# A change to a kernel

A Trainium2 kernel in raw Bass. Each change is traced through the code before it is run; then its result is given, and at the end why.

## The inputs

From the reference program:

~~~python
kernel_name = 'mk_gnn_ffn_d4_gnn_r32_2f7deb'
~~~

The reference program's inputs, by name, type and shape:

~~~text
x: float32 [625, 256]
src: int32 [10000]
dst: int32 [10000]
edge_type_2: int32 [10000]
L0_gnn_W_l: float32 [256, 256]
L0_gnn_W_r: float32 [256, 256]
L0_gnn_b_r: float32 [256]
L0_ffn_ln1_w: float32 [256]
L0_ffn_ln2_w: float32 [256]
L0_ffn_wq: float32 [256, 256]
L0_ffn_wk: float32 [128, 256]
L0_ffn_wv: float32 [128, 256]
L0_ffn_wo: float32 [256, 256]
L0_ffn_router_w: float32 [8, 256]
L0_ffn_w1: float32 [8, 682, 256]
L0_ffn_w2: float32 [8, 256, 682]
L0_ffn_w3: float32 [8, 682, 256]
L1_gnn_W_rel: float32 [2, 256, 256]
L1_gnn_b_rel: float32 [2, 256]
L1_gnn_W_ih: float32 [1024, 256]
L1_gnn_b_ih: float32 [1024]
L1_gnn_b_hh: float32 [1024]
L1_gnn_W1: float32 [128, 256]
L1_gnn_b1: float32 [128]
L1_gnn_W2: float32 [128, 128]
L1_gnn_b2: float32 [128]
L1_gnn_W3: float32 [256, 128]
L1_gnn_b3: float32 [256]
L1_ffn_gamma: float32 [256]
L1_ffn_beta: float32 [256]
L1_ffn_Wr: float32 [256, 8]
L1_ffn_br: float32 [8]
L1_ffn_W1: float32 [8, 256, 512]
L1_ffn_b1: float32 [8, 512]
L1_ffn_W2: float32 [8, 512, 256]
L1_ffn_b2: float32 [8, 256]
L2_gnn_W_u: float32 [8, 256]
L2_gnn_b_u: float32 [8]
L2_gnn_W_v: float32 [8, 256]
L2_ffn_router_w: float32 [8, 256]
L2_ffn_w1: float32 [8, 256, 256]
L2_ffn_b1: float32 [8, 256]
L2_ffn_w2: float32 [8, 256, 256]
L2_ffn_b2: float32 [8, 256]
L3_gnn_dWl1: float32 [3, 256, 256]
L3_gnn_dWr1: float32 [3, 256, 256]
L3_gnn_db1: float32 [3, 256]
L3_gnn_dWl2: float32 [3, 256, 256]
L3_gnn_dWr2: float32 [3, 256, 256]
L3_gnn_db2: float32 [3, 256]
L3_gnn_pool_w: float32 [3, 256]
L3_gnn_uWl1: float32 [2, 256, 256]
L3_gnn_uWr1: float32 [2, 256, 256]
L3_gnn_ub1: float32 [2, 256]
L3_gnn_uWl2: float32 [2, 256, 256]
L3_gnn_uWr2: float32 [2, 256, 256]
L3_gnn_ub2: float32 [2, 256]
L3_ffn_W1: float32 [256, 1024]
L3_ffn_b1: float32 [1024]
L3_ffn_Wg: float32 [1024, 8]
L3_ffn_bg: float32 [8]
L3_ffn_Wd: float32 [8, 1024, 256]
L3_ffn_bd: float32 [8, 256]
~~~

## The kernel

This version passes the check below. Parts that the changes do not touch are left out, as marked.

~~~python
from contextlib import ExitStack
import numpy as np
import concourse.bass as bass
from concourse import mybir
F32 = mybir.dt.float32
BF16 = mybir.dt.bfloat16
F16 = mybir.dt.float16
I32 = mybir.dt.int32
ALU = mybir.AluOpType
ACT = mybir.ActivationFunctionType
AX = mybir.AxisListType
N = 625
D = 256
E = 10000
TP = 125
NT = N // TP
KD = D // 128
# ... lines 18 to 24 left out
ET = E // TP
GE = 4
NG = ET // GE
HALVES = ((0, 375), (375, 250))
HALF_TILES = ((0, 3), (3, 5))
LEVELS = (625, 313, 157, 79)
SLOTS = 128
# ... lines 32 to 54 left out
def tiles(n):
    return [(t, t * TP, min(TP, n - t * TP)) for t in range(-(-n // TP))]
class Fields:
    def __init__(self, *fields):
        self.at, self.size = {}, 0
# ... lines 60 to 65 left out
CONST = Fields(("ident", 128), ("ones", 128), ("iota", 626), ("cos", NT * 64), ("sin", NT * 64),
               ("causal", TP), ("before", TP), ("before8", 64), ("groups", 2 * NG), ("cummean", 3 * 313))
ROWS = Fields(("l0_b_r", D), ("l1_b_rel", 2 * D), ("l1_b3", D))
ROWS3 = Fields(*[(f"l3_db{k}_{i}", D) for i in range(3) for k in (1, 2)],
              *[(f"l3_ub{k}_{i}", D) for i in range(2) for k in (1, 2)])
COLS = Fields(("ln1_w", KD), ("ln2_w", KD), ("b_rel", 2 * KD), ("b_ih", 6), ("b_hh", 6), ("g_b1", 1), ("g_b2", 1),
              ("gamma", KD), ("beta", KD), ("l3_b1", 8), ("b_u", 1), ("l1_br", 1), ("l3_bg", 1))
W0 = Fields(("wl", KD * D), ("wr", KD * D), ("wqkv", KD * 512), ("wo", KD * D), ("router", KD * NX))
W1 = Fields(("w_rel", 2 * KD * D), ("w_ih", KD * 768), ("w1", KD * 128), ("w2", 128), ("w3", D))
WR = Fields(("l1", KD * NX), ("l2", KD * NX), ("l3", 8 * NX), ("wu", KD * NX), ("wv", KD * NX))
WG = Fields(*[(f"d{m}{k}_{i}", KD * D) for i in range(3) for k in (1, 2) for m in "lr"],
            *[(f"u{m}{k}_{i}", KD * D) for i in range(2) for k in (1, 2) for m in "lr"])
SLOT0 = KD * (2 * FULL0 + TAIL0) + M0 * D
def build(nc, io, out):
    with ExitStack() as ctx:
        def sb(name, shape, dt=F32):
            return ctx.enter_context(nc.sbuf_tensor(name, shape, dt))
        def sem(name):
            return ctx.enter_context(nc.semaphore(name))
        const = sb("const", [128, CONST.size])
        rows = sb("rows", [128, ROWS.size])
        cols = sb("cols", [128, COLS.size])
        w0 = sb("w0", [128, max(W0.size, KD * 1024)])
        w1 = sb("w1", [128, W1.size])
        rows3 = w1[:, 0:ROWS3.size]
        wr = sb("wr", [128, WR.size])
        b2s = sb("b2s", [NX, 3 * D])
        poolw = sb("poolw", [128, 3 * D])
        X = sb("X", [TP, NT, D])
        XN = sb("XN", [TP, NT, D])
        XWE = sb("XWE", [TP, NT, D + 1])
        ROOT = sb("ROOT", [TP, NT, D])
        XT = sb("XT", [128, KD, N])
        ST = sb("ST", [128, KD, N])
        AT = sb("AT", [TP, NT, N])
        MB = sb("MB", [128, NT * N])
        arena = sb("arena", [128, max(2 * NT * N, WG.size)])
        ring = sb("ring", [128, 2, SLOT0])
        HT = sb("HT", [128, 8 * N])
        col = sb("col", [TP, 256])
        gate = sb("gate", [TP, 6, NT, NX])
        comb = sb("comb", [TP, NT, NX])
        combT = sb("combT", [NX, N])
        silu = sb("silu", [128, 2, 375])
# ... lines 110 to 116 stand in the diff
            sem(x) for x in ("power_set", "cell_in", "tanh_in", "tanh_in_read", "tanh_out"))
        A0T = arena[0:TP, 0:NT * N].rearrange("p (t n) -> p t n", t=NT)
        A1T = arena[0:TP, NT * N:2 * NT * N].rearrange("p (t n) -> p t n", t=NT)
        AR = (A0T, A1T)
        PS = ctx.enter_context(nc.psum_tensor("PS", [128, 8, 512], F32))
        PF = PS[:, :, :].rearrange("p b n -> p (b n)")
        ident = CONST(const, "ident")
# ... lines 124 to 131 stand in the diff
        dve_full, dve_free = sem("dve_full"), sem("dve_free")
# ... lines 133 to 145 stand in the diff
        hid_full, hid_free, y_full, y_used = ({L: sem(f"{x}{L}") for L in (2,)}
                                              for x in ("hid_full", "hid_free", "y_full", "y_used"))
        silu_ready = sem("silu_ready")
# ... lines 149 to 170 left out
        rows_in, x_biased, skip_biased = sem("rows_in"), sem("x_biased"), sem("skip_biased")
# ... lines 172 to 175 left out
        def view(tensor, at, parts, *shape):
            size = int(np.prod(shape))
            v = tensor[0:parts, at:at + size]
            if len(shape) == 2:
                v = v.rearrange("p (a b) -> p a b", a=shape[0])
            if len(shape) == 3:
                v = v.rearrange("p (a b c) -> p a b c", a=shape[0], b=shape[1])
# ... lines 183 to 195 stand in the diff
        qk = view(MB, 0, TP, NT, 384)
        vv = view(MB, NT * 384, TP, NT, 128)
        rope = view(ROOT[:, :, :].rearrange("p t n -> p (t n)"), 0, TP, 2, 384)
        ahead_mask = scratch[:, 0:N]
        msg = (XWE, ROOT)
        lstm = view(HT, 0, 128, 6, N)
        XH = view(HT, 0, TP, NT, NX * 33)
        larger = view(HT, NT * NX * 33, TP, 2, N)
# ... lines 204 to 213 left out
        shift = [view(col, 200 + 16 * j, TP, 2, NT) for j in range(2)]
# ... lines 215 to 217 left out
        XL = {1: view(MB, 0, TP, 3, D), 2: view(MB, 768, TP, 2, D), 3: view(MB, 1280, TP, 1, D)}
# ... lines 219 to 222 left out
        ADJ = {1: view(HT, 2 * NT * 313, TP, 3, 313), 2: view(HT, (2 * NT + 3) * 313, TP, 2, 157)}
# ... lines 224 to 306 left out
        def _(pe):
# ... lines 308 to 313 left out
            def dve_bank():
                if n["v"] >= 4:
                    pe.wait_ge(dve_free, n["v"] - 3)
                n["v"] += 1
                return 4 + (n["v"] - 1) % 4
            def emptied():
                pe.wait_ge(act_free, n["a"])
                pe.wait_ge(dve_free, n["v"])
# ... lines 322 to 324 left out
            def transposes(src, rows_=N, wait=True, busy=0):
                ts = tiles(rows_)
                for part in (ts[:4], ts[4:]):
# ... lines 328 to 332 left out
                    for t, c0, c in part:
                        if wait:
                            n["xn"] += 1
                            pe.wait_ge(xn_ready, n["xn"])
                        mm = [pe.transpose(PS[:, banks[k], c0 - part[0][1]:c0 - part[0][1] + c],
                                           src[0:c, t, k * 128:(k + 1) * 128], ident[0:c, 0:c]) for k in range(KD)]
                    mm[0].then_inc(dve_full, 1)
                    mm[1].then_inc(act_full, 1)
            def root_tile(bank, src_t, wr_, c0, c):
                for k in range(KD):
# ... lines 343 to 354 stand in the diff
                                       start=(s == 0), stop=(s == len(ts) - 1))
                    mm.then_inc(dve_full, 1)
            def sage(src_t, adj, wl, wr_, rows_):
                for t, c0, c in tiles(rows_):
                    root_tile(act_bank(), src_t, wl, c0, c).then_inc(act_full, 1)
                for t, c0, c in tiles(rows_):
                    root_tile(dve_bank(), src_t, wr_, c0, c).then_inc(dve_full, 1)
                sage_sums(adj, rows_)
            def logits(src_t, w, kk):
# ... lines 364 to 368 left out
                mm.then_inc(dve_full, 1)
# ... lines 370 to 381 left out
            def bias2(which):
                pe.wait_ge(comb_ready, which)
                for part in (range(4), range(4, 5)):
# ... lines 385 to 388 left out
                    mm.then_inc(act_full, 1)
                pe.wait_ge(act_free, n["a"])
                if which == 2:
                    pe.wait_ge(y_used[2], 5 + NX * NT)
                for t in range(NT):
                    bank = dve_bank()
                    pe.matmul(PS[0:TP, bank, 0:D], combT[:, t * TP:(t + 1) * TP], b2s[:, (which - 1) * D:which * D],
                              start=True, stop=True).then_inc(dve_full, 1)
            def y_out(L, i, b, hid, w2, blocks, h_tiles):
                for t in h_tiles:
                    if t % 2 == 0:
                        pe.wait_ge(y_used[L], i * 10 + (5 * b + min(t + 2, NT)))
                    for k in range(blocks):
                        mm = pe.matmul(PS[0:TP, 5 + t // 2, (t % 2) * D:(t % 2 + 1) * D],
                                       hid[:, k, t * TP:(t + 1) * TP], w2[:, k, :],
# ... lines 404 to 460 stand in the diff
                wqkv = wv(w0, W0, "wqkv", KD)
                for t, c0, c in tiles(N):
                    bank = dve_bank()
                    for k in range(KD):
                        mm = pe.matmul(PS[0:c, bank, :], XT[:, k, c0:c0 + c], wqkv[:, k, :],
                                       start=(k == 0), stop=(k == KD - 1))
                    mm.then_inc(dve_full, 1)
                for t, c0, c in tiles(N):
# ... lines 469 to 475 left out
                    mm.then_inc(dve_full, 1)
# ... lines 477 to 490 left out
                def turn(s):
# ... lines 492 to 496 left out
                    for kb in range(t + 1):
                        bank, at = (4 + j, kb * 128) if kb < 4 else (7, j * 128)
# ... lines 499 to 900 left out
            def layer3_moe():
# ... lines 902 to 949 left out
                    down(i)
                pe.wait_ge(ys_taken[3], BLOCKS[3])
# ... lines 952 to 958 stand in the diff
            layer1_moe()
            layer2_gnn()
# ... lines 961 to 964 left out
        def _(dve):
            n = {"v": 0, "chain": 0, "norm": 0}
            def link(ins):
                n["chain"] += 1
                ins.then_inc(chain, 1)
                dve.wait_ge(chain, n["chain"])
            def taken(ins):
                ins.then_inc(dve_free, 1)
            def bank():
                n["v"] += 1
                dve.wait_ge(dve_full, n["v"])
                return 4 + (n["v"] - 1) % 4
            def own_banks():
                dve.wait_ge(dve_free, n["v"])
            def rstd(power_base):
                n["norm"] += 1
                power_base.then_inc(var_ready, 1)
                dve.wait_ge(rstd_ready, n["norm"])
            def turned(pt):
                return PF[0:TP, pt * 512:pt * 512 + NT * 128].rearrange("p (k n) -> p k n", k=NT)[:, :, 0:TP]
            stats = col[:, 32:32 + NT * 6].rearrange("p (t s) -> p t s", t=NT)
# ... lines 986 to 994 left out
            def layer_norm(src, dst, signal, measured=False, times=1.0, plus=1e-5):
# ... lines 996 to 1031 left out
            def take_transposes(dst, rows_=N, scale=None, bias=None):
                ts = tiles(rows_)
                for part in (ts[:4], ts[4:]):
                    if not part:
                        continue
                    c0, c1 = part[0][1], part[-1][1] + part[-1][2]
                    b = bank()
                    if scale is None:
                        taken(dve.tensor_copy(dst[:, 0, c0:c1], PS[:, b, 0:c1 - c0]))
                    elif bias is None:
                        taken(dve.tensor_scalar(dst[:, 0, c0:c1], PS[:, b, 0:c1 - c0], scale[:, 0:1], None, ALU.mult))
                    else:
                        taken(dve.tensor_scalar(dst[:, 0, c0:c1], PS[:, b, 0:c1 - c0], scale[:, 0:1], bias[:, 0:1],
                                                ALU.mult, ALU.add))
            def take_projected(rows_):
                for t, c0, c in tiles(rows_):
                    b = bank()
                    taken(dve.tensor_copy(XWE[0:c, t, 0:D], PS[0:c, b, 0:D]))
# ... lines 1050 to 1055 left out
            def sage(rows_, level, first, finish):
                ts = tiles(rows_)
                rd = 80 + 8 * level
                for t, c0, c in ts:
                    b = bank()
                    if first:
                        link(dve.tensor_scalar(col[0:c, 120 + t:121 + t], PS[0:c, b, D:D + 1], 1.0, None, ALU.max))
                        link(dve.reciprocal(col[0:c, rd + t:rd + t + 1], col[0:c, 120 + t:121 + t]))
                    ins = dve.scalar_tensor_tensor(ROOT[0:c, t, :], PS[0:c, b, 0:D], col[0:c, rd + t:rd + t + 1],
                                                   ROOT[0:c, t, :], ALU.mult, ALU.add)
                    taken(ins)
                    own_banks()
                    finish(t, c)
# ... lines 1069 to 1074 left out
            def chained():
                dve.wait_ge(chain, n["chain"])
# ... lines 1077 to 1249 left out
            def experts(L):
                with dve.Fori(0, NX // 2) as i:
                    for b in range(2):
                        add_expert(L, i, b, range(NT))
# ... lines 1254 to 1341 stand in the diff
                layer_and_rms_norm()
                take_transposes(XT, scale=COLS(cols, "ln1_w"))
                cos = CONST(const, "cos", TP).rearrange("p (t n) -> p t n", t=NT)
                sin = CONST(const, "sin", TP).rearrange("p (t n) -> p t n", t=NT)
                for t in range(NT):
                    b = bank()
                    src = PS[0:TP, b, 0:384].rearrange("p (h n) -> p h n", h=6)
# ... lines 1349 to 1510 left out
                def shifts(h, t0, t1):
                    j = h % 2
                    link(dve.scalar_tensor_tensor(bent[j][:, t0:t1], umax[j][:, t0:t1], -0.2, v08[:, t0:t1, h],
                                                  ALU.mult, ALU.add))
                    link(dve.scalar_tensor_tensor(shift[j][:, 0, t0:t1], umax[j][:, t0:t1], -1.0, bent[j][:, t0:t1],
                                                  ALU.mult, ALU.min))
                    dve.tensor_tensor(shift[j][:, 1, t0:t1], shift[j][:, 0, t0:t1], v08[:, t0:t1, h],
                                      ALU.subtract).then_inc(shift_ready, 1)
# ... lines 1519 to 1640 left out
                        dve.tensor_scalar(PT[0:c, t, 0:kept], CONST(const, "iota", TP)[0:c, 0:kept], own, None,
                                          ALU.is_equal).then_inc(perm_ready, 1)
# ... lines 1643 to 1668 left out
            def layer3_moe():
# ... lines 1670 to 1686 left out
                for t in range(NT):
                    b = bank()
                    taken(dve.tensor_tensor(X[:, t, :], X[:, t, :], PS[0:TP, b, 0:D], ALU.add))
                own_banks()
                mix_rows(3)
            def own_norm():
# ... lines 1693 to 1699 stand in the diff
            layer1_moe()
            layer2_gnn()
# ... lines 1702 to 1705 left out
        def _(act):
# ... lines 1707 to 1709 left out
            def bank():
                n["a"] += 1
                act.wait_ge(act_full, n["a"])
                return (n["a"] - 1) % 4
            def take_transposes(dst, rows_=N, scale=None, bias=None):
                ts = tiles(rows_)
                for part in (ts[:4], ts[4:]):
                    if not part:
                        continue
                    c0, c1 = part[0][1], part[-1][1] + part[-1][2]
                    b = bank()
                    act.activation(dst[:, 1, c0:c1], PS[:, b, 0:c1 - c0], ACT.Identity,
                                   scale=1.0 if scale is None else scale[:, 1:2],
                                   bias=0.0 if bias is None else bias[:, 1:2]).then_inc(act_free, 1)
            def take_projected(rows_):
                for t, c0, c in tiles(rows_):
                    b = bank()
                    act.activation(XWE[0:c, t, 0:D], PS[0:c, b, 0:D], ACT.Copy).then_inc(act_free, 1)
            def feature_major(m_blocks, func, dst, bias):
                for m in range(m_blocks):
                    for c0, c in HALVES:
                        b = bank()
                        act.activation(dst(m)[:, c0:c0 + c], PS[:, b, 0:c], func, bias=bias(m)).then_inc(act_free, 1)
            def take_logits(name):
                for c0, c in HALVES:
                    b = bank()
                    act.activation(combT[:, c0:c0 + c], PS[0:NX, b, 0:c], ACT.Identity,
                                   bias=COLS(cols, name, NX)).then_inc(act_free, 1)
            def gating(L):
# ... lines 1739 to 1753 stand in the diff
                rsum = col[:, 164:166]
                rinv = col[:, 166:168]
                def weigh(s):
# ... lines 1757 to 1761 left out
                    act.activation(probs[:, j, 0:keys], PF[0:TP, j * 1024:j * 1024 + keys], ACT.Exp,
                                   bias=nmx[:, j:j + 1], scale=0.125, accum_out=rsum[:, j:j + 1]).then_inc(probs_ready, 1)
                def normalise(s):
# ... lines 1765 to 1767 left out
                    act.activation(probs[:, j, 0:keys], probs[:, j, 0:keys], ACT.Identity,
                                   scale=rinv[:, j:j + 1]).then_inc(scaled_ready, 1)
# ... lines 1770 to 1943 left out
            def layer3_moe():
# ... lines 1945 to 1957 left out
                for i in range(BLOCKS[3]):
# ... lines 1959 to 1961 left out
                    act.activation(xs[3][i % 2][:, 0:4, :], PS[:, 2 * (i % 2), :].rearrange("p (m n) -> p m n", m=4),
                                   ACT.Copy).then_inc(left_taken, 1)
                turn_comb()
            edges()
            act.wait_ge(small_in, 16 * 5)
# ... lines 1967 to 1975 left out
        def _(pool):
            pool.memset(power[:, :], -0.5).then_inc(power_set, 1)
            pool.wait_ge(power_set, 1)
            def rstd(j):
                pool.wait_ge(var_ready, j + 1)
                pool.tensor_tensor(col[:, 8:8 + NT], col[:, 0:NT], power[:, :], ALU.pow).then_inc(rstd_ready, 1)
            def bias_to_x(bias, normed):
# ... lines 1983 to 1990 stand in the diff
            pool.iota(number_i[:, 1:1 + MOST], [[SLOTS, MOST]], base=2 * N + 2 * NT,
# ... lines 1992 to 1997 stand in the diff
                               ALU.pow).then_inc(rstd_ready, 1)
            rstd(2)
# ... lines 2000 to 2028 left out
            pool.wait_ge(small_in, 16 * 5)
            pool.memset(wuv, 0.0).then_inc(wuv_ready, 1)
            pool.wait_ge(wuv_ready, 1)
            for at, name in ((0, "wu"), (32, "wv")):
                pool.tensor_copy(wuv[:, :, at:at + NX], wv(wr, WR, name, KD)).then_inc(wuv_ready, 1)
            for j in range(5, 9):
                rstd(j)
            pool.wait_ge(gnn3_in, 96)
            bias_to_x(ROWS3(rows3, "l3_ub2_0", TP), 8 * NT)
            for i in range(2):
                pool.wait_ge(perm_ready, pooled_tiles[i])
                for t, c0, c in tiles(LEVELS[i]):
                    pool.wait_ge(skip_ready, NT * i + t + 1)
                    pool.tensor_tensor(SKIP[i][0:c, t, :], SKIP[i][0:c, t, :],
                                       ROWS3(rows3, f"l3_ub1_{i}", TP)[0:c, :], ALU.add).then_inc(skip_biased, 1)
            rstd(9)
# ... lines 2045 to 2057 stand in the diff
            br = COLS.at["l1_br"][0]
            sp.dma_start(route[:, 304:304 + NX], io["cols"][0:NX, br:br + 1].rearrange("e o -> o e").broadcast_to([128, NX]),
                         allow_slow_non_contiguous=True).then_inc(router_in, 16)
            sp.dma_start(poolw[:, :], io["poolw"].broadcast_to([128, 3 * D])).then_inc(small_in, 16)
            def gnn3_part(j):
                part = WG.size // 5
                if j < 5:
                    sp.dma_start(arena[:, j * part:(j + 1) * part],
                                 io["gnn3"][:, j * part:(j + 1) * part]).then_inc(gnn3_in, 16)
                else:
                    sp.dma_start(rows3, io["rows3"].broadcast_to([128, ROWS3.size])).then_inc(gnn3_in, 16)
            def experts(L, size):
# ... lines 2070 to 2075 left out
                sp.wait_ge(act_free, hidden_turned["uv"])
# ... lines 2077 to 2186 left out
    put("iota", np.tile(np.arange(626), (128, 1)))
# ... lines 2188 to 2199 left out
    put("groups", np.tile(np.concatenate([NG - g, g + 1]), (128, 1)))
# ... lines 2201 to 2259 left out
    arrays, io = {}, {}
    for name, v in host.items():
        arrays[f"in_{name}"] = np.ascontiguousarray(v)
        io[name] = nc.dram_tensor(f"in_{name}", v.shape, mybir.dt.from_np(v.dtype), kind="ExternalInput").ap()
# ... lines 2264 to 2266 left out
~~~

## The check

Each version is built for the chip and then run in the instruction-level simulator with its race detector on. The run must end, and the outputs must be finite and agree with the reference within bounds. A version can fail by a data race, a semaphore race, a deadlock, NaN or inf, wrong values, a read of memory that it has not written, or a refusal by the build. The simulator fills memory that was never written with NaN and refuses most reads of bytes that still belong to an earlier tile.

## Change 1, to the kernel above

~~~diff
--- before.py
+++ after.py
@@ -110,7 +110,11 @@
         zeros = sb("zeros", [1, 512], BF16)
         bsum = sb("bsum", [128, 6])
         ranges = sb("ranges", [1, 3 * NT], I32)
-        inside_ready, ranges_ready = sem("inside_ready"), sem("ranges_ready")
+        inside_ready, counted, ranges_ready = sem("inside_ready"), sem("counted"), sem("ranges_ready")
+        patterns_out, patterns_ready, groups_in, tables_in = (
+            sem(x) for x in ("patterns_out", "patterns_ready", "groups_in", "tables_in"))
+        src_in, dst_in, means_ready, var_taken, root_added = (
+            sem(x) for x in ("src_in", "dst_in", "means_ready", "var_taken", "root_added"))
         power = sb("power", [TP, NT])
         scratch = sb("scratch", [TP, 2 * NT * NX * NX])
         power_set, cell_in, tanh_in, tanh_in_read, tanh_out = (
@@ -124,8 +128,8 @@
         ones = CONST(const, "ones")
         def wv(tensor, fields, name, k):
             return fields(tensor, name).rearrange("p (k n) -> p k n", k=k)
-        const_in, w0_in, x_in, edges_in, small_in, gnn3_in, w1_3_in = (
-            sem(n) for n in ("const_in", "w0_in", "x_in", "edges_in", "small_in", "gnn3_in", "w1_3_in"))
+        const_in, w0_in, x_in, type_in, small_in, gnn3_in, w1_3_in = (
+            sem(n) for n in ("const_in", "w0_in", "x_in", "type_in", "small_in", "gnn3_in", "w1_3_in"))
         slot_in = [sem(f"slot_in{b}") for b in range(2)]
         out_done = sem("out_done")
         act_full, act_free = sem("act_full"), sem("act_free")
@@ -133,13 +137,12 @@
         chain = sem("chain")
         onehots, edge_mm = sem("onehots"), sem("edge_mm")
         adj_full, adj_copied, adj_copied_act = sem("adj_full"), sem("adj_copied"), sem("adj_copied_act")
+        assert GE * NG == ET
         var_ready, rstd_ready = sem("var_ready"), sem("rstd_ready")
         xn_ready = sem("xn_ready")
         gnn_weights_used = sem("gnn_weights_used")
         layer_done = sem("layer_done")
         zeros_ready, at_ready, rope_ready = sem("zeros_ready"), sem("at_ready"), sem("rope_ready")
-        root_full = sem("root_full")
-        root_ready = sem("root_ready")
         scores_full, nmax_ready, probs_ready = sem("scores_full"), sem("nmax_ready"), sem("probs_ready")
         pt_full, pt_copied, y_out_full, y_taken = (sem(x) for x in ("pt_full", "pt_copied", "y_out_full", "y_taken"))
         logit_ready, exp_ready, comb_ready = sem("logit_ready"), sem("exp_ready"), sem("comb_ready")
@@ -183,13 +186,20 @@
             return v
         gate64 = view(scratch, 0, TP, 2, NT, NX * NX)
         nodes = view(MB, 0, TP, 3 * ET).bitcast(I32).rearrange("p (a e) -> p a e", a=3)
-        nodef = view(MB, 3 * ET, TP, 3, ET)
+        srcf = view(MB, 3 * ET, TP, ET)
+        keyf = view(MB, 4 * ET, TP, ET)
+        dstf = view(MB, 5 * ET, TP, ET)
         iota16 = view(MB, 6 * ET, TP, 313).bitcast(F16)
+        target16 = view(MB, 6 * ET + 313, TP, NT * TP).bitcast(F16).rearrange("p (d c) -> p d c", d=NT)
         src_hot = HT[0:TP, 0:GE * 313].bitcast(BF16).rearrange("p (q n) -> p q n", q=GE)
         dst_hot = HT[0:TP, GE * 313:GE * (313 + TP)].bitcast(BF16).rearrange("p (q n) -> p q n", q=GE)
-        inside = view(HT, 2000, TP, NT, ET)
-        local = view(HT, 2400, TP, NT, ET)
-        work = HT[0:1, 2800:2800 + 3 * NT * NG + 4 * NT]
+        inside = HT[0:TP, 1760:1760 + NT * ET // 2].bitcast(BF16).rearrange("p (d e) -> p d e", d=NT)
+        inside_flat = inside.rearrange("p d e -> p (d e)")
+        above = HT[0:TP, 1960:1960 + (NT + 1) * ET // 2].bitcast(BF16).rearrange("p (d e) -> p d e", d=NT + 1)
+        numbers = view(HT, 2200, TP, 626 + 2 * NT * TP).bitcast(I32)
+        sums = view(HT, 2200, TP, NT - 1, D + 1)
+        work = HT[0:1, 4100:4100 + 3 * NT * NG + 4 * NT]
+        AB = arena[0:TP, 0:2 * NT * N].rearrange("p (r t n) -> p r t n", r=2, t=NT)
         qkT = view(HT, 0, 128, 3, N)
         probs = view(HT, 3 * N, TP, 2, N)
         pT = [view(HT, 5 * N, TP, NT, 2 * TP), view(ST[:, :, :].rearrange("p k n -> p (k n)"), 0, TP, NT, 2 * TP)]
@@ -343,12 +353,10 @@
                     mm = pe.matmul(PS[0:c, bank, 0:D], src_t[:, k, c0:c0 + c], wr_[:, k, :],
                                    start=(k == 0), stop=(k == KD - 1))
                 return mm
-            def sage_sums(adj, rows_, adj_tiles=False):
+            def sage_sums(adj, rows_):
                 ts = tiles(rows_)
                 emptied()
                 for t, c0, c in ts:
-                    if adj_tiles:
-                        pe.wait_ge(at_ready, t + 1)
                     bank = dve_bank()
                     for s, s0, sc in ts:
                         mm = pe.matmul(PS[0:c, bank, 0:D + 1], adj[0:sc, s, c0:c0 + c], XWE[0:sc, s, :],
@@ -404,57 +412,82 @@
                                        start=(k == 0), stop=(k == blocks - 1))
                     mm.then_inc(y_full[L], 1)
             def edges():
-                pe.wait_ge(const_in, 16)
-                pe.wait_ge(inside_ready, NT)
-                for d in range(NT):
-                    mm = pe.matmul(PS[0:1, 7, d * ET:(d + 1) * ET], ones[0:TP, 0:1], inside[:, d, :],
-                                   start=True, stop=True)
-                mm.then_inc(dve_full, 4)
-                n["v"] = 4
-                transposes(XN)
-                pe.wait_ge(w0_in, 16)
-                emptied()
-                for t, c0, c in tiles(N):
-                    root_tile(dve_bank(), XT, wv(w0, W0, "wl", KD), c0, c).then_inc(dve_full, 1)
-                emptied()
-                pe.wait_ge(ranges_ready, 1)
-                for d in range(NT):
+                pe.wait_ge(inside_ready, 2)
+                mm = pe.matmul(PS[0:1, 7, 0:NT * ET], above[:, 0, 0:1], inside_flat, start=True, stop=True)
+                mm.then_inc(dve_full, 7)
+                n["v"] = 7
+                for _ in range(24):
+                    pe.matmul(PS[0:TP, 6, 0:2 * TP], inside_flat[:, 0:TP], inside_flat[:, 0:2 * TP], start=True, stop=True)
+                wl, wr_ = wv(w0, W0, "wl", KD), wv(w0, W0, "wr", KD)
+                def side_bank():
+                    if n["a"] >= 2:
+                        pe.wait_ge(act_free, n["a"] - 1)
+                    n["a"] += 1
+                    return 7 - (n["a"] - 1) % 2
+                def turn_nodes(ts):
+                    for k in range(KD):
+                        bank = side_bank()
+                        for t in ts:
+                            pe.wait_ge(xn_ready, t + 1)
+                            mm = pe.transpose(PS[:, bank, (t - ts[0]) * TP:(t - ts[0] + 1) * TP],
+                                              XN[:, t, k * 128:(k + 1) * 128], ident[0:TP, 0:TP])
+                        mm.then_inc(act_full, 1)
+                def sum_tile(t, bank):
+                    pe.wait_ge(at_ready, t + 1)
+                    pe.wait_ge(act_free, 9)
+                    for s in range(NT):
+                        mm = pe.matmul(PS[0:TP, bank, 0:D + 1], AT[:, s, t * TP:(t + 1) * TP], XWE[:, s, :],
+                                       start=(s == 0), stop=(s == NT - 1))
+                    return mm
+                def beside(d):
+                    if d == 0:
+                        pe.wait_ge(const_in, 16)
+                        turn_nodes(range(4))
+                        turn_nodes(range(4, 5))
+                        n["xn"] = NT
+                    if d == 1:
+                        pe.wait_ge(w0_in, 16)
+                        pe.wait_ge(act_free, n["a"])
+                        for t in range(NT):
+                            root_tile(side_bank(), XT, wl, t * TP, TP).then_inc(act_full, 1)
+                    if d == 2:
+                        for t in range(NT):
+                            root_tile(side_bank(), XT, wr_, t * TP, TP).then_inc(act_full, 1)
+                    for t in {2: (0, 1), 3: (2,), 4: (3,)}.get(d, ()):
+                        sum_tile(t, side_bank()).then_inc(act_full, 1)
+                    if d == 4:
+                        sum_tile(4, dve_bank()).then_inc(dve_full, 1)
+                def limits(d):
+                    if d == 1:
+                        pe.wait_ge(ranges_ready, 2)
                     start = pe.value_load(ranges[0:1, d:d + 1], min_val=0, max_val=NG - 1)
                     stop = pe.value_load(ranges[0:1, NT + d:NT + d + 1], min_val=1, max_val=NG)
-                    shift = pe.value_load(ranges[0:1, 2 * NT + d:2 * NT + d + 1], min_val=0, max_val=NT * NG)
-                    if d:
-                        pe.wait_ge(adj_copied, d)
-                        pe.wait_ge(adj_copied_act, d)
-                    else:
+                    return start, stop, pe.value_load(ranges[0:1, 2 * NT + d:2 * NT + d + 1], min_val=0, max_val=NT * NG)
+                pe.wait_ge(ranges_ready, 1)
+                start, stop, shift = limits(0)
+                for d in range(NT):
+                    base = 3 * (d % 2)
+                    if d >= 2:
+                        pe.wait_ge(adj_copied_act, d - 1)
+                    if d == 0:
                         pe.wait_ge(zeros_ready, 1)
-                    for m in range(NT):
-                        pe.matmul(PS[0:TP, m, 0:2 * TP], zeros[:, 0:TP], zeros[:, 0:2 * TP], start=True, stop=False)
+                    for b in range(3):
+                        pe.matmul(PS[0:TP, base + b, 4 * TP:512], zeros[:, 0:TP], zeros[:, 0:512 - 4 * TP], start=True, stop=False)
                     with pe.Fori(start, stop) as i:
                         for q in range(GE):
                             pe.wait_ge(onehots, shift * GE + i * GE + (q + 1))
                             for m in range(NT):
-                                mm = pe.matmul(PS[0:TP, m, 0:2 * TP], src_hot[:, q, m * TP:(m + 1) * TP],
-                                               dst_hot[:, q, :], start=False, stop=False)
+                                mm = pe.matmul(PS[0:TP, base + m // 2, m % 2 * 2 * TP:(m % 2 + 1) * 2 * TP],
+                                               src_hot[:, q, m * TP:(m + 1) * TP], dst_hot[:, q, :],
+                                               start=False, stop=False)
                             mm.then_inc(edge_mm, 1)
-                    for m in range(NT):
-                        mm = pe.matmul(PS[0:TP, m, 0:2 * TP], zeros[:, 0:TP], zeros[:, 0:2 * TP],
-                                       start=False, stop=True)
+                    for b in range(3):
+                        mm = pe.matmul(PS[0:TP, base + b, 4 * TP:512], zeros[:, 0:TP], zeros[:, 0:512 - 4 * TP], start=False, stop=True)
                     mm.then_inc(adj_full, 1)
-                    if d >= 3:
-                        pe.wait_ge(root_ready, d - 2)
-                    for k in range(KD):
-                        pe.matmul(PS[0:TP, 5 + d % 3, 0:D], XT[:, k, d * TP:(d + 1) * TP],
-                                  wv(w0, W0, "wr", KD)[:, k, :], start=(k == 0), stop=False)
-                    if d == 0:
-                        pe.wait_ge(rows_in, 16)
-                    pe.matmul(PS[0:TP, 5 + d % 3, 0:D], ones[0:1, 0:TP], ROWS(rows, "l0_b_r", 1),
-                              start=False, stop=True).then_inc(root_full, 1)
-                pe.wait_ge(root_ready, NT)
-                pe.wait_ge(adj_copied, NT)
-                pe.wait_ge(adj_copied_act, NT)
-            def layer0_gnn():
-                pe.wait_ge(small_in, 16 * 5)
-                sage_sums(AT, N, adj_tiles=True)
+                    if d + 1 < NT:
+                        start, stop, shift = limits(d + 1)
+                    beside(d)
+                pe.wait_ge(act_free, n["a"])
             def layer0_attention():
                 transposes(ROOT, busy=18)
                 emptied()
@@ -952,7 +985,7 @@
                 bias2(3)
             pe.sem_inc(edge_mm, GE * NG + GE)
             edges()
-            layer0_gnn()
+            pe.wait_ge(small_in, 16 * 5)
             layer0_attention()
             layer0_moe()
             layer1_gnn()
@@ -1254,88 +1287,109 @@
                 dve.wait_ge(y_used[L], 5 + NX * NT)
             def edges():
                 dve.sem_inc(onehots, GE * NG)
+                n["norm"] = 1
                 dve.memset(zeros[:, :], 0.0).then_inc(zeros_ready, 1)
-                dve.wait_ge(x_in, 16)
-                layer_norm(X, XN, True)
-                dve.wait_ge(const_in, 16)
-                dve.tensor_copy(iota16, CONST(const, "iota", TP))
+                dve.memset(above[:, 0, :], 1.0).then_inc(inside_ready, 1)
+                dve.memset(above[:, NT, :], 0.0)
                 dve.memset(XWE[:, :, D:D + 1], 1.0)
                 dve.memset(no_edge, -NEG)
-                dve.wait_ge(edges_in, 48)
-                link(dve.tensor_copy(nodef, nodes))
-                for d in range(NT):
-                    ins = dve.tensor_scalar(local[:, d, :], nodef[:, 1, :], -float(d * TP), None, ALU.add)
+                dve.wait_ge(patterns_out, 2)
+                dve.tensor_copy(iota16, numbers[:, 0:626]).then_inc(patterns_ready, 1)
+                dve.tensor_copy(target16.rearrange("p d c -> p (d c)"), numbers[:, 626:626 + 2 * NT * TP]
+                                ).then_inc(patterns_ready, 1)
+                dve.wait_ge(dst_in, 32)
+                link(dve.tensor_copy(dstf, nodes[:, 1, :]))
+                for d in range(1, NT):
+                    ins = dve.tensor_scalar(above[:, d, :], dstf, float(d * TP), None, ALU.is_ge)
                 link(ins)
-                for d in range(NT):
-                    ins = dve.tensor_scalar(scratch[:, d * ET:(d + 1) * ET], local[:, d, :], 0.0, None, ALU.is_ge)
-                link(ins)
-                for d in range(NT):
-                    dve.scalar_tensor_tensor(inside[:, d, :], local[:, d, :], float(TP),
-                                             scratch[:, d * ET:(d + 1) * ET], ALU.is_lt,
-                                             ALU.mult).then_inc(inside_ready, 1)
-                dve.wait_ge(inside_ready, NT)
-                for d in range(NT):
-                    ins = dve.scalar_tensor_tensor(local[:, d, :], nodef[:, 2, :], float(TP), local[:, d, :],
-                                                   ALU.mult, ALU.add)
-                link(ins)
-                for d in range(NT):
-                    ins = dve.scalar_tensor_tensor(local[:, d, :], local[:, d, :], 1.0, inside[:, d, :],
-                                                   ALU.add, ALU.mult)
-                link(ins)
-                link(dve.tensor_scalar(local, local, -1.0, None, ALU.add))
-                dve.wait_ge(dve_full, 4)
-                n["v"] = 4
+                dve.tensor_tensor(inside, above[:, 0:NT, :], above[:, 1:NT + 1, :], ALU.subtract).then_inc(inside_ready, 1)
+                dve.wait_ge(groups_in, 16)
+                dve.wait_ge(dve_full, 7)
+                n["v"] = 7
                 found = work[:, 0:NT * NG].rearrange("p (d g) -> p d g", d=NT)
-                first, last = (work[:, (1 + j) * NT * NG:(2 + j) * NT * NG].rearrange("p (d g) -> p d g", d=NT)
-                               for j in range(2))
+                ends = work[:, NT * NG:3 * NT * NG].rearrange("p (a d g) -> p a d g", a=2, d=NT)
                 lim = work[:, 3 * NT * NG:3 * NT * NG + 4 * NT].rearrange("p (a d) -> p a d", a=4)
                 dve.tensor_reduce(found, PS[0:1, 7, 0:NT * ET].rearrange("p (d g q) -> p d g q", d=NT, q=GE), AX.X,
-                                  ALU.add).then_inc(dve_free, 4)
-                dve.wait_ge(dve_free, 4)
-                take_transposes(XT)
-                link(dve.tensor_scalar(found, found, 0.0, None, ALU.is_gt))
+                                  ALU.add).then_inc(dve_free, 7)
+                dve.wait_ge(dve_free, 7)
                 weights = CONST(const, "groups", 1).rearrange("p (a g) -> p a g", a=2)
-                for j, v in enumerate((first, last)):
-                    link(dve.tensor_tensor(v, found, weights[:, j:j + 1, :].broadcast_to([1, NT, NG]), ALU.mult))
-                    link(dve.tensor_reduce(lim[:, j, :], v, AX.X, ALU.max))
-                link(dve.tensor_scalar(lim[:, 0, :], lim[:, 0, :], 1.0, None, ALU.max))
-                link(dve.tensor_scalar(lim[:, 0, :], lim[:, 0, :], -1.0, float(NG), ALU.mult, ALU.add))
-                link(dve.tensor_scalar(lim[:, 3, :], lim[:, 0, :], 1.0, None, ALU.add))
-                link(dve.tensor_tensor(lim[:, 1, :], lim[:, 1, :], lim[:, 3, :], ALU.max))
-                link(dve.tensor_tensor(lim[:, 3, :], lim[:, 1, :], lim[:, 0, :], ALU.subtract))
-                link(dve.memset(lim[:, 2, :], float(NG)))
-                for d in range(1, NT):
-                    link(dve.tensor_tensor(lim[:, 2, d:d + 1], lim[:, 2, d - 1:d], lim[:, 3, d - 1:d], ALU.add))
-                link(dve.tensor_tensor(lim[:, 2, :], lim[:, 2, :], lim[:, 0, :], ALU.subtract))
-                dve.tensor_copy(ranges[:, :], lim[:, 0:3, :].rearrange("p a d -> p (a d)")).then_inc(ranges_ready, 1)
-                take_projected(N)
+                for a in range(2):
+                    ins = dve.scalar_tensor_tensor(ends[:, a], found, 0.0, weights[:, a:a + 1, :].broadcast_to([1, NT, NG]),
+                                                   ALU.is_gt, ALU.mult)
+                link(ins)
+                link(dve.tensor_reduce(lim[:, 0:2, :], ends, AX.X, ALU.max))
+                link(dve.tensor_scalar(lim[:, 2, :], lim[:, 0, :], 1.0, None, ALU.max))
+                link(dve.tensor_scalar(lim[:, 0, :], lim[:, 2, :], -1.0, float(NG), ALU.mult, ALU.add))
+                link(dve.scalar_tensor_tensor(lim[:, 1, :], lim[:, 0, :], 1.0, lim[:, 1, :], ALU.add, ALU.max))
+                dve.tensor_copy(ranges[:, 0:2 * NT + 1], work[:, 3 * NT * NG:3 * NT * NG + 2 * NT + 1]).then_inc(ranges_ready, 1)
+                dve.wait_ge(src_in, 32)
+                dve.tensor_copy(srcf, nodes[:, 0, :]).then_inc(chain, 1)
+                dve.wait_ge(type_in, 32)
+                dve.tensor_copy(keyf, nodes[:, 2, :]).then_inc(chain, 1)
+                n["chain"] += 2
+                chained()
+                link(dve.scalar_tensor_tensor(keyf, keyf, float(N), dstf, ALU.mult, ALU.add))
+                dve.wait_ge(patterns_ready, 2)
                 dve.wait_ge(ranges_ready, 1)
-                for d in range(NT):
+                def limits(d):
+                    if d == 1:
+                        dve.wait_ge(ranges_ready, 2)
                     start = dve.value_load(ranges[0:1, d:d + 1], min_val=0, max_val=NG - 1)
                     stop = dve.value_load(ranges[0:1, NT + d:NT + d + 1], min_val=1, max_val=NG)
-                    shift = dve.value_load(ranges[0:1, 2 * NT + d:2 * NT + d + 1], min_val=0, max_val=NT * NG)
+                    return start, stop, dve.value_load(ranges[0:1, 2 * NT + d:2 * NT + d + 1], min_val=0, max_val=NT * NG)
+                def shifts():
+                    link(dve.tensor_tensor(lim[:, 3, :], lim[:, 1, :], lim[:, 0, :], ALU.subtract))
+                    link(dve.memset(lim[:, 2, :], float(NG)))
+                    for d in range(1, NT):
+                        link(dve.tensor_tensor(lim[:, 2, d:d + 1], lim[:, 2, d - 1:d], lim[:, 3, d - 1:d], ALU.add))
+                    link(dve.tensor_tensor(lim[:, 2, :], lim[:, 2, :], lim[:, 0, :], ALU.subtract))
+                    dve.tensor_copy(ranges[:, 2 * NT + 1:3 * NT], lim[:, 2, 1:NT]).then_inc(ranges_ready, 1)
+                def both_types(d):
+                    cut = slice(d * TP, (d + 1) * TP)
+                    dve.wait_ge(adj_copied_act, d + 1)
+                    dve.tensor_tensor(AT[:, :, cut], A0T[:, :, cut], A1T[:, :, cut], ALU.add).then_inc(at_ready, 1)
+                def finish(t, of):
+                    link(dve.tensor_scalar(col[0:TP, 120 + t:121 + t], of[:, D:D + 1], 1.0, None, ALU.max))
+                    link(dve.reciprocal(col[0:TP, 80 + t:81 + t], col[0:TP, 120 + t:121 + t]))
+                    dve.wait_ge(root_added, t + 2)
+                    ins = dve.scalar_tensor_tensor(X[:, t, :], of[:, 0:D], col[0:TP, 80 + t:81 + t], X[:, t, :],
+                                                   ALU.mult, ALU.add)
+                    link(ins)
+                    ins = dve.bn_stats(stats[:, t, :], X[:, t, :])
+                    return ins
+                def finish_taken(t):
+                    dve.wait_ge(act_free, 15 + t)
+                    return finish(t, sums[:, t, :])
+                start, stop, shift = limits(0)
+                for d in range(NT):
                     with dve.Fori(start, stop) as i:
                         for q in range(GE):
                             j = bass.ds(i * GE + q, 1)
                             dve.wait_ge(edge_mm, shift * GE + i * GE + (q + 1))
-                            dve.tensor_scalar(src_hot[:, q, :], iota16, nodef[:, 0, j], None, ALU.is_equal)
-                            dve.tensor_scalar(dst_hot[:, q, :], iota16[:, 0:2 * TP], local[:, d, j], None,
+                            dve.tensor_scalar(src_hot[:, q, :], iota16, srcf[:, j], None, ALU.is_equal)
+                            dve.tensor_scalar(dst_hot[:, q, :], target16[:, d, :], keyf[:, j], None,
                                               ALU.is_equal).then_inc(onehots, 1)
-                    dve.wait_ge(adj_full, d + 1)
-                    for r in range(2):
-                        ins = dve.tensor_copy(AR[r][:, 3:NT, d * TP:(d + 1) * TP], PS[0:TP, 3:NT, r * TP:(r + 1) * TP])
-                    ins.then_inc(adj_copied, 1)
-                dve.wait_ge(adj_copied, NT)
-                dve.wait_ge(adj_copied_act, NT)
-                for d in range(NT):
-                    cut = slice(d * TP, (d + 1) * TP)
-                    dve.tensor_tensor(AT[:, :, cut], A0T[:, :, cut], A1T[:, :, cut], ALU.add).then_inc(at_ready, 1)
-            def layer0_gnn():
-                dve.wait_ge(at_ready, NT)
-                dve.wait_ge(root_ready, NT)
-                sage(N, 0, True, add_to_x)
-                chained()
-                link(dve.bn_stats(stats[:, NT - 1, :], X[:, NT - 1, :]))
+                    if d == 0:
+                        shifts()
+                    if d + 1 < NT:
+                        start, stop, shift = limits(d + 1)
+                    if d:
+                        both_types(d - 1)
+                    for t in {3: (0,), 4: (1, 2)}.get(d, ()):
+                        finish_taken(t)
+                dve.wait_ge(adj_full, NT)
+                cut = slice((NT - 1) * TP, N)
+                dve.tensor_copy(AB[:, :, 2:4, cut], PS[0:TP, 1, 0:4 * TP].rearrange("p (m r c) -> p r m c", m=2, r=2))
+                dve.tensor_copy(AB[:, :, 4, cut], PS[0:TP, 2, 0:2 * TP].rearrange("p (r c) -> p r c", r=2)
+                                ).then_inc(adj_copied, 1)
+                dve.wait_ge(adj_copied, 1)
+                both_types(NT - 1)
+                finish_taken(NT - 2)
+                b = bank()
+                dve.wait_ge(act_free, 18)
+                ins = finish(NT - 1, PS[0:TP, b, 0:D + 1])
+                taken(ins)
+                own_banks()
             def layer0_attention():
                 dve.memset(ahead_mask[:, 0:N - TP], 0.0)
                 dve.tensor_copy(ahead_mask[:, N - TP:N], CONST(const, "causal", TP))
@@ -1693,7 +1747,7 @@
                 link(dve.tensor_copy(col[:, 16:17], col[:, 0:1]))
             edges()
             dve.wait_ge(small_in, 16 * 5)
-            layer0_gnn()
+            dve.wait_ge(tables_in, 32)
             layer0_attention()
             layer0_moe()
             layer1_gnn()
@@ -1739,15 +1793,54 @@
                 act.wait_ge(logit_ready, L + 1)
                 act.activation(gate[:, 1], gate[:, 1], ACT.Exp).then_inc(exp_ready, 1)
             def edges():
-                take_transposes(XT)
-                for d in range(NT):
+                total, neg_mean, squares, shift = (col[:, a:a + NT] for a in (24, 32, 40, 48))
+                act.wait_ge(x_in, 32)
+                for t in range(NT):
+                    ins = act.activation(XN[:, t, :], X[:, t, :], ACT.Copy, accum_out=total[:, t:t + 1])
+                ins.then_inc(means_ready, 1)
+                act.wait_ge(means_ready, 1)
+                act.activation(neg_mean, total, ACT.Copy, scale=-1.0 / D).then_inc(means_ready, 1)
+                act.wait_ge(means_ready, 2)
+                for t in range(NT):
+                    ins = act.activation(XN[:, t, :], X[:, t, :], ACT.Square, bias=neg_mean[:, t:t + 1],
+                                         accum_out=squares[:, t:t + 1])
+                ins.then_inc(var_ready, 1)
+                act.wait_ge(rstd_ready, 1)
+                for t in range(NT):
+                    act.activation(XN[:, t, :], X[:, t, :], ACT.Identity, scale=col[:, 8 + t:9 + t],
+                                   bias=shift[:, t:t + 1]).then_inc(xn_ready, 1)
+                def take(dst, src):
+                    b = n["a"]
+                    n["a"] += 1
+                    act.wait_ge(act_full, n["a"])
+                    act.activation(dst, PS[0:dst.shape[0], 7 - b % 2, 0:src], ACT.Copy).then_inc(act_free, 1)
+                def adjacency(d):
+                    cut = slice(d * TP, (d + 1) * TP)
+                    base = 3 * (d % 2)
                     act.wait_ge(adj_full, d + 1)
-                    for r in range(2):
-                        ins = act.activation(AR[r][:, 0:3, d * TP:(d + 1) * TP], PS[0:TP, 0:3, r * TP:(r + 1) * TP],
+                    for b in range(2 if d < NT - 1 else 1):
+                        ins = act.activation(AB[:, :, 2 * b:2 * b + 2, cut],
+                                             PS[0:TP, base + b, 0:4 * TP].rearrange("p (m r c) -> p r m c", m=2, r=2),
+                                             ACT.Copy)
+                    if d < NT - 1:
+                        ins = act.activation(AB[:, :, 4, cut], PS[0:TP, base + 2, 0:2 * TP].rearrange("p (r c) -> p r c", r=2),
                                              ACT.Copy)
                     ins.then_inc(adj_copied_act, 1)
-                    act.wait_ge(root_full, d + 1)
-                    act.activation(ROOT[:, d, :], PS[0:TP, 5 + d % 3, 0:D], ACT.Copy).then_inc(root_ready, 1)
+                for d in range(NT):
+                    adjacency(d)
+                    if d == 0:
+                        for k in range(KD):
+                            take(XT[:, k, 0:4 * TP], 4 * TP)
+                        for k in range(KD):
+                            take(XT[:, k, 4 * TP:N], TP)
+                    if d == 1:
+                        for t in range(NT):
+                            take(XWE[:, t, 0:D], D)
+                    if d == 2:
+                        for t in range(NT):
+                            take(ROOT[:, t, :], D)
+                    for t in {2: (0, 1), 3: (2,), 4: (3,)}.get(d, ()):
+                        take(sums[:, t, :], D + 1)
             def layer0_attention():
                 take_transposes(XT, scale=COLS(cols, "ln1_w"))
                 nmx = col[:, 162:164]
@@ -1983,8 +2076,18 @@
                 pool.wait_ge(xn_ready, normed)
                 pool.tensor_tensor(X[:, :, :], X[:, :, :], bias.unsqueeze(1).broadcast_to([TP, NT, D]),
                                    ALU.add).then_inc(x_biased, 1)
-            rstd(0)
+            pool.iota(numbers[:, 0:626], [[1, 626]], base=0, channel_multiplier=0).then_inc(patterns_out, 1)
+            pool.iota(numbers[:, 626:626 + 2 * NT * TP].rearrange("p (d r c) -> p d r c", d=NT, r=2),
+                      [[TP, NT], [N, 2], [1, TP]], base=0, channel_multiplier=0).then_inc(patterns_out, 1)
+            neg_mean, squares, shift = (col[:, a:a + NT] for a in (32, 40, 48))
+            pool.wait_ge(var_ready, 1)
+            pool.tensor_scalar(col[:, 0:NT], squares, 1.0 / D, 1e-5, ALU.mult, ALU.add).then_inc(var_taken, 1)
+            pool.wait_ge(var_taken, 1)
+            pool.tensor_tensor(col[:, 8:8 + NT], col[:, 0:NT], power[:, :], ALU.pow).then_inc(var_taken, 1)
+            pool.wait_ge(var_taken, 2)
+            pool.tensor_tensor(shift, neg_mean, col[:, 8:8 + NT], ALU.mult).then_inc(rstd_ready, 1)
             pool.wait_ge(const_in, 16)
+            pool.wait_ge(tables_in, 32)
             pool.tensor_tensor(upper, CONST(const, "before", TP), ident[0:TP, 0:TP], ALU.add).then_inc(pattern_ready, 1)
             pool.tensor_copy(ones16, ones[0:TP, 0:TP]).then_inc(pattern_ready, 1)
             pool.iota(number_i[:, 0:1], [[0, 1]], base=1, channel_multiplier=1).then_inc(numbered, 1)
@@ -1992,6 +2095,14 @@
                       channel_multiplier=1).then_inc(numbered, 1)
             pool.wait_ge(numbered, 2)
             pool.tensor_copy(number, number_i).then_inc(pattern_ready, 1)
+            pool.wait_ge(rows_in, 16)
+            pool.wait_ge(xn_ready, NT)
+            pool.tensor_tensor(X[:, :, :], X[:, :, :], ROWS(rows, "l0_b_r", TP).unsqueeze(1).broadcast_to([TP, NT, D]),
+                               ALU.add).then_inc(root_added, 1)
+            pool.wait_ge(root_added, 1)
+            for t in range(NT):
+                pool.wait_ge(act_free, 10 + t)
+                pool.tensor_tensor(X[:, t, :], X[:, t, :], ROOT[:, t, :], ALU.add).then_inc(root_added, 1)
             pool.wait_ge(var_ready, 2)
             two = col[:, 0:208].rearrange("p (a n) -> p a n", a=2)
             pool.tensor_tensor(two[:, :, 8:8 + NT], two[:, :, 0:NT], power[:, :].unsqueeze(1).broadcast_to([TP, 2, NT]),
@@ -2045,13 +2156,22 @@
             exchange(3)
         @block.sync
         def _(sp):
-            sp.dma_start(X[:, :, :], io["x"]).then_inc(x_in, 16)
-            sp.dma_start(nodes[:, 0, :], io["src"]).then_inc(edges_in, 16)
-            sp.dma_start(nodes[:, 1, :], io["dst"]).then_inc(edges_in, 16)
-            sp.dma_start(nodes[:, 2, :], io["etype"]).then_inc(edges_in, 16)
-            sp.dma_start(const[:, :], io["const"]).then_inc(const_in, 16)
+            def in_rows(dst, src, signal):
+                for p0, p1 in ((0, 120), (120, TP)):
+                    sp.dma_start(dst[p0:p1], src[p0:p1]).then_inc(signal, 16)
+            in_rows(nodes[:, 1, :], io["dst"], dst_in)
+            g0 = CONST.at["groups"][0]
+            g1 = g0 + 2 * NG
+            sp.dma_start(const[0:1, g0:g1], io["const"][0:1, g0:g1]).then_inc(groups_in, 16)
+            in_rows(X, io["x"], x_in)
+            in_rows(nodes[:, 0, :], io["src"], src_in)
+            in_rows(nodes[:, 2, :], io["etype"], type_in)
+            c0 = CONST.at["iota"][0]
+            sp.dma_start(const[:, 0:c0], io["const"][:, 0:c0]).then_inc(const_in, 16)
             sp.dma_start(w0[:, 0:W0.size], io["w0"]).then_inc(w0_in, 16)
             sp.dma_start(rows[:, :], io["rows"].broadcast_to([128, ROWS.size])).then_inc(rows_in, 16)
+            for a, b in ((c0, g0), (g1, CONST.size)):
+                sp.dma_start(const[:, a:b], io["const"][:, a:b]).then_inc(tables_in, 16)
             for dst, name in ((cols[:, :], "cols"), (w1[:, :], "w1"),
                               (wr[:, :], "wr"), (b2s[:, :], "b2s")):
                 sp.dma_start(dst, io[name]).then_inc(small_in, 16)
~~~

### Trace

1. Hunks in order.
   - Semaphores: new names such as `counted`, `patterns_out`, `root_added`. `type_in` replaces `edges_in`, and `root_full`/`root_ready` go.
   - Views: `srcf`, `keyf`, `dstf`, `target16` in MB; `inside`, `above`, `numbers`, `sums`, `work` in HT; `AB` over arena.
   - PE: `sage_sums` loses `adj_tiles`. `edges` is rewritten over banks 0-5 (adjacency) and 6-7 (side work). `layer0_gnn` goes.
   - DVE: `edges` is rewritten and now includes the layer-0 finish.
   - ACT: takes the layer norm, adjacency copies and side-bank copies.
   - Pool: iotas, variance, `X` plus bias plus `ROOT`.
   - SP: split loads; `const` arrives in pieces.

2. Space. ET=80, GE=4, NG=20.
   - HT words: `src_hot` 0-1252, `dst_hot` 1252-1752, `inside` 1760-1960, `above` 1960-2200, `numbers` 2200-4076, `work` 4100-4420; HT has 5000. `sums` spans 2200-3228 over `numbers`.
   - MB words: dstf ends at 480, `iota16` at 793, `target16` at 1418, of 3125.
   - Can ACT write `sums` while DVE reads `numbers`? The `sums` write follows `act_full` from `sum_tile`, which waits `at_ready`. DVE raises that after `dve.wait_ge(patterns_ready, 2)`. Ordered.

3. Patterns and keys. The second iota gives d*125 + r*625 + c, at most 1249, exact in F16. `keyf` = type*625 + dst, so column r*125+c of `dst_hot` matches. `above[:, d]` is dst>=125d, row 0 is ones and row 5 zeros, so the subtraction gives one-hot ranges. The `above[:, NT]` memset precedes linked operations on the same strict-FIFO engine, and `link(ins)` waits before the subtract.

4. Limits. `found` sums groups of four; `ends` holds NG-g and g+1 where found>0.
   - lim0's maximum is NG-first. lim2 = max(that,1), and lim0 = NG-lim2 = first. lim1 = max(start+1, last+1).
   - Is the first shift right before `shifts()` runs? The copy of 11 words takes lim2[0] = NG-start, which is what `shifts()` later computes as NG-lim0[0]. Equal.
   - `ranges[11:15]` comes from the second copy; both engines wait `ranges_ready` 2 in `limits(1)`. DVE reaches `shifts()` after its d=0 loop, which needs only PE's d=0 loop, so no cycle.

5. Edge handshake. `edge_mm` starts at 84 and `onehots` at 80. With d=0 and i=start, DVE waits 81..84, already met; PE waits `onehots` 81. The fifth slot waits 85, which is PE's first use of slot 0. For d=1, shift = NG+len0-start1 continues the count, as does the last d.

6. Accumulation. For d, the start matmul writes columns 500-512 of banks base..base+2 on 125 partitions. The Trainium skill's PSUM page says the first matmul of a group clears bits over the whole bank in the quadrants written, and later ones overwrite where clear. Hence edge products start fresh in columns 0-500. Every range has at least one group, so every read column is written. In bank base+2, columns 250-500 are neither written nor read.

7. Bank reuse. Base is 0,3,0,3,0. At d=2 PE waits `adj_copied_act` 1, at d=4 it waits 3; ACT alone empties d=0..3. At d=4 ACT takes bank 0 and DVE banks 1 and 2: no shared bank. `both_types(4)` waits `adj_copied_act` 5 after its own `adj_copied`, so both halves of arena are complete.

8. Side banks. ACT indices: transposes 0-3, wl 4-8, wr 9-13, sums 14-17; bank 7-(b%2). `side_bank` with n waits act_free n-1, freeing index n-2.
   - Does `sum_tile(4, dve_bank())` meet an untaken bank 7? After `n["v"] = 7`, `dve_bank` returns 4+7%4=7. Index 16 (sum 2) also used bank 7, while the side wait only reached 16. But `sum_tile(4)` waits `at_ready` 5, which needs ACT's `adjacency(4)`, issued after ACT took index 16. That FIFO order closes it.
   - The count in bank 7 is read before `ranges_ready` 1, which PE waits before its transposes.

9. Deadlock walk.
   - PE `beside(2)` needs at_ready 2: DVE gives it after its d=2 loop, with `adjacency(1)` done.
   - DVE d=3 `finish_taken(0)` needs act_free 15: ACT takes index 14 after `adjacency(2)`, and PE issued it in `beside(2)`.
   - DVE d=4 `finish_taken(2)` needs 17: PE `beside(3)` needs at_ready 3, set before `finish_taken(0)`.
   - Last, `finish_taken(3)` needs 18, and PE issues sum 3 on at_ready 4, from DVE's d=4 `both_types(3)`. No ring.

10. X and the norm.
   - ACT reads `X` after `x_in` 32 (two loads of 16). Total, mean and squares pass through `means_ready` 1, 2 and `var_ready` 1. Pool steps through `var_taken` 1, 2, then `rstd_ready` 1; shift = -mean*rstd.
   - Does `stats` (col 32-62) clobber neg_mean, squares or shift? `bn_stats` follows `root_added`, for which Pool waited `xn_ready` 5, after ACT's last read of shift. Closed.
   - Pool adds the bias after `xn_ready` 5, then `ROOT` tile t after act_free 10+t, which matches index 9+t. DVE waits root_added t+2: one bias increment plus t+1 tiles.
   - `XT` is complete at act_free 4 and XWE at 9, both waited. XWE's ones column precedes at_ready on DVE.

11. Counters and loads. dve_full and dve_free end at 8, `n["a"]` at 18, `n["xn"]` at 5, `n["norm"]` at 1, all as later code continues.
   - `const` 0-256 comes with `const_in`, groups row 0 with `groups_in`, the rest with `tables_in` 32. Printed readers are covered: PE `ident`, DVE groups on partition 0, Pool and DVE `tables_in`. Other readers of `groups`, and the place of `number_i`, are left out.
   - The removed `rows_in` wait on PE moves to Pool, and DVE follows through `root_added`. Pool touches only SBUF in its new instructions.

12. Remaining legality. The four-dimensional `AB` copies keep partitions in dim 0, with three free dims inside one bank. The count matmul is 1x400 in one bank. `dve.tensor_reduce` reads that bank and is fenced by dve_free 7. Local `shift` names hide the outer list only inside their own functions.

13. Weighing. No step ended in a failure. The riskiest new access is PE's write of sum 4 into bank 7, closed by `pe.wait_ge(at_ready, t + 1)` together with ACT's order. Left-out users of the renamed semaphores are the residual doubt. The forecast is a pass.

Verdict before the run: it passes the check (chance of passing: 84 in 100).

### Result

The version passed the check. It also gave the right result on a Trainium2 chip.

## Why change 1 passed

A near version read memory that it had not written, or went out of bounds:

~~~text
RuntimeError: Attempt to read data for sbuf tensor const (id: 6) accessed memory that's uninitialized
~~~

From that version to this one:

~~~diff
--- before.py
+++ after.py
@@ -472,6 +472,6 @@
                     if d == 0:
                         pe.wait_ge(zeros_ready, 1)
-                    for b, c in ((0, 4 * TP), (1, 4 * TP), (2, 2 * TP)):
-                        pe.matmul(PS[0:TP, base + b, 0:c], zeros[:, 0:TP], zeros[:, 0:c], start=True, stop=False)
+                    for b in range(3):
+                        pe.matmul(PS[0:TP, base + b, 4 * TP:512], zeros[:, 0:TP], zeros[:, 0:512 - 4 * TP], start=True, stop=False)
                     with pe.Fori(start, stop) as i:
                         for q in range(GE):
@@ -482,6 +482,6 @@
                                                start=False, stop=False)
                             mm.then_inc(edge_mm, 1)
-                    for b, c in ((0, 4 * TP), (1, 4 * TP), (2, 2 * TP)):
-                        mm = pe.matmul(PS[0:TP, base + b, 0:c], zeros[:, 0:TP], zeros[:, 0:c], start=False, stop=True)
+                    for b in range(3):
+                        mm = pe.matmul(PS[0:TP, base + b, 4 * TP:512], zeros[:, 0:TP], zeros[:, 0:512 - 4 * TP], start=False, stop=True)
                     mm.then_inc(adj_full, 1)
                     if d + 1 < NT:
@@ -2167,9 +2167,9 @@
             in_rows(nodes[:, 0, :], io["src"], src_in)
             in_rows(nodes[:, 2, :], io["etype"], type_in)
-            c0, c1 = CONST.at["iota"][0], CONST.at["cos"][0]
+            c0 = CONST.at["iota"][0]
             sp.dma_start(const[:, 0:c0], io["const"][:, 0:c0]).then_inc(const_in, 16)
             sp.dma_start(w0[:, 0:W0.size], io["w0"]).then_inc(w0_in, 16)
             sp.dma_start(rows[:, :], io["rows"].broadcast_to([128, ROWS.size])).then_inc(rows_in, 16)
-            for a, b in ((c1, g0), (g1, CONST.size)):
+            for a, b in ((c0, g0), (g1, CONST.size)):
                 sp.dma_start(const[:, a:b], io["const"][:, a:b]).then_inc(tables_in, 16)
             for dst, name in ((cols[:, :], "cols"), (w1[:, :], "w1"),
~~~

The easiest break was the split load of `const`. Before the change one DMA filled the whole tensor. Now `const[:, 0:c0]` (0 to 256), row 0 of the groups columns, and two `tables_in` DMAs fill it. With `for a, b in ((c0, g0), (g1, CONST.size))` these cover 256 to 1836 and 1876 to 2815 on all partitions.

The near version started the first piece at `c1 = CONST.at["cos"][0]`, 882, so no DMA wrote the 626 iota columns, 256 to 882. The layer-0 edge code no longer reads them, since `iota16` now comes from Pool's `numbers`. The pooling code still does: `CONST(const, "iota", TP)[0:c, 0:kept]`. The message names `const` and uninitialized memory but no instruction.

Here the range is written, and `dve.wait_ge(tables_in, 32)` before `layer0_attention()` waits for both DMAs in full, 2 × 16. The deciding rule, that a version can fail by a read of memory that it has not written, comes from the check and the message. That a DMA's data has landed only at its full count of 16 is what the Trainium skill's DMA page states. The only groups row loaded is row 0, which the one printed reader, `CONST(const, "groups", 1)`, uses.

The trace in hindsight. Step 11 decided it, by dividing `const` among its loads, but it never named a surviving iota reader, such as the one in the pooling code. Step 11 is also false in "the rest with `tables_in` 32": those DMAs skip columns 1836 to 1876, so groups rows 1 to 127 are loaded by nothing.

The other recounted numbers hold: 84 and 80 at the start, side indices 0 to 17, bank 7 for the last sum, act_free 15 to 18, `dve_full` ending at 8.

Step 11 rested on left-out lines for other groups readers and `number_i`, and step 13 for users of renamed semaphores. The passing run settles these for the simulator, and the right result on the chip supports them there.

To carry over. When one load of a constant table is split into column ranges, add up the ranges against the table's fields and search for every remaining reader of each field, including later layers, even where the changed code stops using it.
